# Folding the value bias into the output bias, and moving the value evacuation from the Vector engine to the Scalar engine

A Trainium2 kernel in raw Bass, reviewed for correctness before it was run.

## The reference

~~~python
import numpy as np
import jax
import jax.numpy as jnp
def _softmax(x, axis=-1):
    return jax.nn.softmax(x, axis=axis)
def _gelu(x):
    return jax.nn.gelu(x, approximate=True)
def _silu(x):
    return jax.nn.silu(x)
def _sigmoid(x):
    return jax.nn.sigmoid(x)
def _layernorm(x, axis=-1, eps=1e-05):
    m = jnp.mean(x, axis=axis, keepdims=True)
    v = jnp.var(x, axis=axis, keepdims=True)
    return (x - m) / jnp.sqrt(v + eps)
def _scatter_add(tgt, idx, src, axis=0):
    return tgt.at[idx].add(src)
def _segment_sum(src, seg, n):
    return jax.ops.segment_sum(src, seg, n)
kernel_name = 'mk_macaron_d1_jaxref_r8_245403'
def setup_inputs(seed: int=0):
    np.random.seed(seed)
    _w = jnp.asarray
    def _L0_attn_setup():
        import jax, jax.numpy as jnp
        import numpy as np
        HIDDEN = 128
        N_HEADS = 16
        D_HEAD = HIDDEN // N_HEADS
        def _rope(q, k):
            B, H, N, d = q.shape
            inv_freq = 1.0 / 10000.0 ** (jnp.arange(0, d, 2, dtype=jnp.float32) / d)
            pos = jnp.arange(N, dtype=jnp.float32)
            thetas = pos[:, None] * inv_freq[None, :]
            cos, sin = (jnp.cos(thetas), jnp.sin(thetas))
            def rot(x):
                xp = x.reshape(B, H, N, d // 2, 2)
                xx, xy = (xp[..., 0], xp[..., 1])
                rx = xx * cos - xy * sin
                ry = xx * sin + xy * cos
                return jnp.stack([rx, ry], axis=-1).reshape(B, H, N, d)
            return (rot(q), rot(k))
        key = jax.random.key(seed)
        ks = jax.random.split(key, 9)
        B, N, Hd = (4, 256, HIDDEN)
        s = 1.0 / np.sqrt(Hd)
        return {'x': jax.random.normal(ks[0], (B, N, Hd), jnp.float32), 'Wq': jax.random.normal(ks[1], (Hd, Hd), jnp.float32) * s, 'bq': jax.random.normal(ks[2], (Hd,), jnp.float32) * 0.02, 'Wk': jax.random.normal(ks[3], (Hd, Hd), jnp.float32) * s, 'bk': jax.random.normal(ks[4], (Hd,), jnp.float32) * 0.02, 'Wv': jax.random.normal(ks[5], (Hd, Hd), jnp.float32) * s, 'bv': jax.random.normal(ks[6], (Hd,), jnp.float32) * 0.02, 'Wo': jax.random.normal(ks[7], (Hd, Hd), jnp.float32) * s, 'bo': jax.random.normal(ks[8], (Hd,), jnp.float32) * 0.02}
    _L0_attn_in = _L0_attn_setup()
    def _L0_ffn_setup():
        import jax, jax.numpy as jnp
        import numpy as np
        EPS = 1e-05
        def _quantize(W):
            gamma = jnp.mean(jnp.abs(W))
            return jnp.clip(jnp.round(W / (gamma + EPS)), -1.0, 1.0)
        key = jax.random.key(seed)
        k_x, k_w1, k_b1, k_w2, k_b2 = jax.random.split(key, 5)
        n_embd = 128
        d_ff = 4 * n_embd
        B, S = (4, 512)
        bound1 = 1.0 / np.sqrt(n_embd)
        bound2 = 1.0 / np.sqrt(d_ff)
        x = jax.random.normal(k_x, (B, S, n_embd), dtype=jnp.float32)
        W1 = jax.random.uniform(k_w1, (d_ff, n_embd), jnp.float32, -bound1, bound1)
        b1 = jax.random.uniform(k_b1, (d_ff,), jnp.float32, -bound1, bound1)
        W2 = jax.random.uniform(k_w2, (n_embd, d_ff), jnp.float32, -bound2, bound2)
        b2 = jax.random.uniform(k_b2, (n_embd,), jnp.float32, -bound2, bound2)
        return {'x': x, 'W1': W1, 'b1': b1, 'W2': W2, 'b2': b2}
    _L0_ffn_in = _L0_ffn_setup()
    _d = {'L0_attn_x': _L0_attn_in['x'], 'L0_attn_Wq': _L0_attn_in['Wq'], 'L0_attn_bq': _L0_attn_in['bq'], 'L0_attn_Wk': _L0_attn_in['Wk'], 'L0_attn_bk': _L0_attn_in['bk'], 'L0_attn_Wv': _L0_attn_in['Wv'], 'L0_attn_bv': _L0_attn_in['bv'], 'L0_attn_Wo': _L0_attn_in['Wo'], 'L0_attn_bo': _L0_attn_in['bo'], 'L0_ffn_W1': _L0_ffn_in['W1'], 'L0_ffn_b1': _L0_ffn_in['b1'], 'L0_ffn_W2': _L0_ffn_in['W2'], 'L0_ffn_b2': _L0_ffn_in['b2']}
    _x0 = _d['L0_attn_x']
    _d['L0_attn_x'] = jax.random.normal(jax.random.fold_in(jax.random.key(seed), 1), (8, 512, 128), dtype=_x0.dtype)
    del _x0
    return _d
def reference(L0_attn_x, L0_attn_Wq, L0_attn_bq, L0_attn_Wk, L0_attn_bk, L0_attn_Wv, L0_attn_bv, L0_attn_Wo, L0_attn_bo, L0_ffn_W1, L0_ffn_b1, L0_ffn_W2, L0_ffn_b2):
    def _L0_attn_ref(x, Wq, bq, Wk, bk, Wv, bv, Wo, bo):
        import jax, jax.numpy as jnp
        import numpy as np
        HIDDEN = 128
        N_HEADS = 16
        D_HEAD = HIDDEN // N_HEADS
        def _rope(q, k):
            B, H, N, d = q.shape
            inv_freq = 1.0 / 10000.0 ** (jnp.arange(0, d, 2, dtype=jnp.float32) / d)
            pos = jnp.arange(N, dtype=jnp.float32)
            thetas = pos[:, None] * inv_freq[None, :]
            cos, sin = (jnp.cos(thetas), jnp.sin(thetas))
            def rot(x):
                xp = x.reshape(B, H, N, d // 2, 2)
                xx, xy = (xp[..., 0], xp[..., 1])
                rx = xx * cos - xy * sin
                ry = xx * sin + xy * cos
                return jnp.stack([rx, ry], axis=-1).reshape(B, H, N, d)
            return (rot(q), rot(k))
        B, N, _ = x.shape
        H, d = (N_HEADS, D_HEAD)
        q = (x @ Wq.T + bq).reshape(B, N, H, d).transpose(0, 2, 1, 3)
        k = (x @ Wk.T + bk).reshape(B, N, H, d).transpose(0, 2, 1, 3)
        v = (x @ Wv.T + bv).reshape(B, N, H, d).transpose(0, 2, 1, 3)
        q, k = _rope(q, k)
        scores = jnp.einsum('bhnd,bhmd->bhnm', q, k) / jnp.sqrt(jnp.asarray(d, x.dtype))
        attn = jax.nn.softmax(scores, axis=-1)
        out = jnp.einsum('bhnm,bhmd->bhnd', attn, v)
        out = out.transpose(0, 2, 1, 3).reshape(B, N, H * d)
        return out @ Wo.T + bo
    def _L0_ffn_ref(x, W1, b1, W2, b2):
        import jax, jax.numpy as jnp
        import numpy as np
        EPS = 1e-05
        def _quantize(W):
            gamma = jnp.mean(jnp.abs(W))
            return jnp.clip(jnp.round(W / (gamma + EPS)), -1.0, 1.0)
        Wq1 = _quantize(W1)
        Wq2 = _quantize(W2)
        h = jax.nn.relu(jnp.einsum('bsd,fd->bsf', x, Wq1) + b1)
        out = jnp.einsum('bsf,df->bsd', h, Wq2) + b2
        return out
    x = L0_attn_x
    x = x + 0.5 * _L0_ffn_ref(_layernorm(x, axis=-1), L0_ffn_W1, L0_ffn_b1, L0_ffn_W2, L0_ffn_b2)
    x = x + _L0_attn_ref(_layernorm(x, axis=-1), L0_attn_Wq, L0_attn_bq, L0_attn_Wk, L0_attn_bk, L0_attn_Wv, L0_attn_bv, L0_attn_Wo, L0_attn_bo)
    x = x + 0.5 * _L0_ffn_ref(_layernorm(x, axis=-1), L0_ffn_W1, L0_ffn_b1, L0_ffn_W2, L0_ffn_b2)
    return x
_drawn_inputs = setup_inputs
def setup_inputs(seed=0):
    import zlib
    import numpy as np
    out = dict(_drawn_inputs(seed))
    spreads = {}
    factors = {'L0_attn_Wq': 8.0,
     'L0_attn_bq': 8.0,
     'L0_attn_Wk': 8.0,
     'L0_attn_bk': 8.0,
     'L0_attn_Wv': 7.37,
     'L0_attn_bv': 33.914,
     'L0_attn_Wo': 8.0,
     'L0_attn_bo': 200.0,
     'L0_ffn_b1': 8.0,
     'L0_ffn_b2': 59.625}
    for name, (base, spread) in spreads.items():
        noise = np.random.default_rng([zlib.crc32(name.encode()), seed]).standard_normal(out[name].shape)
        drawn = base * np.exp(spread * noise) if base else spread * noise
        out[name] = jnp.asarray(drawn.astype(out[name].dtype))
    for name, factor in factors.items():
        out[name] = (out[name] * factor).astype(out[name].dtype)
    return out
~~~

## The kernel before

This version passed the check below.

Parts that the change does not touch are left out, as marked.

~~~python
from contextlib import ExitStack
import numpy as np
import concourse.bass as bass
from concourse import mybir
ALU = mybir.AluOpType
ACT = mybir.ActivationFunctionType
AX_X = mybir.AxisListType.X
F32 = mybir.dt.float32
F32R = mybir.dt.float32r
F16 = mybir.dt.float16
BF16 = mybir.dt.bfloat16
P = 128
B, S, D = 8, 512, 128
H = 16
DH = D // H
F = 512
T = S // P
FT = F // P
QUAD = 4
NQ = H // QUAD
NPAIR = H // 2
PARTS = 2
PROD = PARTS * PARTS * DH
ROWS_EXP = 64
MAX_AT = ROWS_EXP - PARTS
ROWS_MAX = MAX_AT
STEPS = NPAIR * T
QSTEPS = 2 * T
ALL_STEPS = B * STEPS
ALL_QUADS = B * NQ
LEAD = 12
RING = 4
UNITS = 3
WIN = 48
ODD = 16
LN_EPS = 1e-5
Q_EPS = 1e-5
SCALE = float(DH) ** -0.5
STACK_LANDED = 16 * 4
ROPE_STEPS = 5
SPLIT_STEPS = 2
COLUMNS = [slice(32 * c, 32 * c + 32) for c in range(4)]
WHOLE = [slice(0, P)]
FIRST_CONST_DMAS = 4
LATE_CONST_DMAS = 4
AHEAD = {"ffn1": 4, "attn": 2, "k": 2, "q": 2, "v": 1, "out": -1, "ffn2": -1}
PE_FIRST = """
# ... lines 48 to 80 left out
PE_STEADY = """
# ... lines 82 to 114 left out
PLANS = [PE_FIRST] + [PE_STEADY] * (B - 1)
ACT_PLANS = PLANS
DVE_PLANS = PLANS
# ... lines 118 to 129 left out
USERS = [("max", k) for k in range(LEAD)]
COUNTS = {"max": LEAD, "exp": 0}
# ... lines 132 to 137 left out
USE_OF = {user: use for use, user in enumerate(USERS)}
def on(kind, b):
    return {"ffn1": b + 4 < B, "proj": b + 2 < B, "values": b + 1 < B, "post": b > 0}[kind]
OPEN_BANKS = {("ffn1_up", 0): (2, 3, 4, 5), ("ffn1_up", 1): (1, 3, 4, 1), ("ffn1_up", 2): (2, 3, 4, 2), ("ffn1_up", 3): (7, 0, 7, 0)}
# ... lines 142 to 145 left out
PROLOGUE = (first_ffn("T", 0, 1) + first_ffn("up", 0, 2) + first_ffn("down", 0, 6) + first_ffn("T", 1, 1)
# ... lines 147 to 149 left out
BESIDE_MAX = {0: first_ffn("down", 2, 0)[0:1], 1: first_ffn("down", 2, 0)[1:2], 2: first_ffn("down", 2, 0)[2:3],
# ... lines 151 to 153 left out
MAX_T_BEFORE = 9
OPEN_ACC = 7
OPEN_BANK = {use[0]: use[3] for use in PROLOGUE if use[0][0] in "qk"}
FILL = {("ffn1_up", 0, 0): 6, ("attn_T", 0, 0): 38, ("k", 0, 0): 3, ("ffn1_T", 0, 2): 8, ("ffn1_up", 0, 2): 8}
FILL_FIRST = 20
FILL_GAMMA = 20
FILL_BEFORE_EXP = 6
END_FILL_HEADS = 4
END_FILL_OUT = 4
END_FILL_NORM = 24
END_FILL_SPLIT = 8
END_FILL_HIDDEN = 6
def wait(engine, semaphore, value):
    if value > 0:
        engine.wait_ge(semaphore, value)
def macaron_layer(nc, x, wqk, bqk, wv, bv, wo, bo, w1, b1, w2, b2, ident, rope_cos, rope_sin, out):
    with ExitStack() as ctx:
        def sb(name, shape, dt=F32):
            return ctx.enter_context(nc.sbuf_tensor(name, shape, dt))
        def psum(name, shape, dt=F32):
            return ctx.enter_context(nc.psum_tensor(name, shape, dt))
        def sem(name):
            return ctx.enter_context(nc.semaphore(name))
# ... lines 177 to 179 left out
        k_stack = sb("k_stack", [P, 2, NPAIR, S], F32R)
        v_heads = sb("v_heads", [P, 2, T * NPAIR, WIN])
        hidden = sb("hidden", [P, FT, S])
        w1_raw = sb("w1_raw", [P, F])
        w2_raw = sb("w2_raw", [P, FT, D])
        w1_q = sb("w1_q", [P, F], F16)
        w2_q = sb("w2_q", [P, FT, D])
        w_proj = sb("w_proj", [P, 6, D])
        b1_col = sb("b1_col", [P, FT])
        bqk_col = sb("bqk_col", [P, 4])
        rows = sb("rows", [P, 3, D])
        b2_half = sb("b2_half", [P, 1, D])
        bv_rows = sb("bv_rows", [P, T, D])
        ident_f = sb("ident_f", [P, P])
        ones_f = sb("ones_f", [P, P])
        cos_t = sb("cos_t", [P, S])
        sin_t = sb("sin_t", [P, S])
        abs_sum = sb("abs_sum", [P, 2])
        thr = sb("thr", [P, 3, 2])
        minus_half = sb("minus_half", [P, T])
        normed = {n: sb(f"normed_{n}", [P, T, D]) for n in ("ffn1", "attn", "ffn2")}
        stats = {n: sb(f"stats_{n}", [P, T, 6]) for n in normed}
        mean_var = {n: sb(f"mean_var_{n}", [P, T, 2]) for n in normed}
        var_eps = {n: sb(f"var_eps_{n}", [P, T]) for n in normed}
        rstd = {n: sb(f"rstd_{n}", [P, T]) for n in normed}
# ... lines 205 to 226 left out
        scratch = {n: nc.dram_tensor(f"{n}_scratch", [2, PARTS, PARTS, P, S], F32, kind="Internal").ap() for n in "qk"}
        s_x = [sem(f"x_landed_{j}") for j in range(B)]
        s_ident = sem("ident_landed")
        s_w1 = sem("w1_landed")
        s_w2 = sem("w2_landed")
        s_b1 = sem("b1_landed")
        s_const = sem("q_k_rope_consts_landed")
        s_late = sem("v_out_consts_landed")
        s_minus_half = sem("minus_half_set")
        s_ones = sem("ones_set")
        s_row_sign = sem("row_sign_ready")
        s_still = sem("still_rows_ready")
        s_rows_landed = [sem(f"stack_rows_landed_{k}") for k in ("even_first", "even_second", "odd_first", "odd_second")]
        s_v_fill = sem("v_heads_filled_with_constants")
        s_bv = sem("bv_rows_ready")
        s_b2 = sem("b2_landed")
        s_b2h = sem("b2_half_ready")
        s_abs = sem("abs_sum_ready")
        s_gamma = sem("gamma_in_psum")
        s_thr = sem("thresholds_done")
        s_wq = sem("weights_quantised")
        s_stats = {n: sem(f"stats_done_{n}") for n in normed}
        s_var = {n: sem(f"var_ready_{n}") for n in normed}
        s_vareps = {n: sem(f"var_eps_ready_{n}") for n in normed}
        s_rstd = {n: sem(f"rstd_ready_{n}") for n in normed}
        s_normed = {n: sem(f"normed_{n}_ready") for n in normed}
        s_xb = {n: sem(f"xb_{n}_ready") for n in xb}
# ... lines 254 to 310 left out
        s_end_y = sem("end_y_ready")
        def bank_of(b):
            if b == OPEN_ACC:
                return heads_acc[:]
# ... lines 315 to 337 left out
            return {"attn_T": s_xT, "v": s_v, "out_T": s_outT, "out": s_x2,
                    "ffn1_down": s_x1, "ffn2_down": s_y}[name], index + 1
        def stacked(j, g):
            if j == 0 and g == 0:
                return s_stack_first, STACK_LANDED
            return s_stack[2 * (j % 2) + g // 2], (j // 2 + 1) * STACK_LANDED
        last = B - 1
        ends = [slice(h * T // 2, (h + 1) * T // 2) for h in range(2)]
        end_columns = [slice(h * S // 2, (h + 1) * S // 2) for h in range(2)]
        def end_up_bank(h, f):
            return bank_of(1 + 2 * h + f // 2)[:, f % 2 * (S // 2):(f % 2 + 1) * (S // 2)]
        block = ctx.enter_context(nc.Block())
        def batch_rows(j):
            return resid[:, j * T:(j + 1) * T, :]
        def ln_apply(engine, n, j):
            engine.wait_ge(s_rstd[n], j + 1)
            wait(engine, s_T[n], j)
            for t in range(T):
                engine.tensor_scalar(normed[n][:, t, :], resid[:, j * T + t, :], mean_var[n][:, t, 0:1],
                                     rstd[n][:, t:t + 1], ALU.subtract, ALU.mult).then_inc(s_normed[n], 1)
        def rotate_begin(engine, n, j):
            done = j * ROPE_STEPS
            engine.wait_ge(s_qk[n], j)
            wait(engine, s_rope[n], done)
            engine.tensor_tensor(rope_a[n][:], qk[n][:], cos_t[:], ALU.mult).then_inc(s_rope[n], 1)
        def rotate_end(engine, n, j):
# ... lines 364 to 366 left out
            engine.wait_ge(s_rope[n], done + 2)
            engine.tensor_tensor(rope_a[n][:], rope_a[n][:], rope_b[n][:], ALU.add).then_inc(s_rope[n], 1)
        def rope_parts(engine, n, j):
            done = j * ROPE_STEPS
            engine.wait_ge(s_rope[n], done + 3)
            wait(engine, s_scratch[n], j * 16 * PARTS)
            engine.tensor_scalar(qk_parts[n][:, 0, :], rope_a[n][:], 1.0, 0.0, ALU.mult, ALU.add).then_inc(s_rope[n], 1)
            engine.wait_ge(s_rope[n], done + 4)
            engine.tensor_tensor(qk_parts[n][:, 1, :], rope_a[n][:], qk_parts[n][:, 0, :].bitcast(F32),
                                 ALU.subtract).then_inc(s_rope[n], 1)
        @block.sync
        def _(sp):
            def load_x(j):
                sp.dma_start(batch_rows(j), x[j].rearrange("(p t) d -> p t d", t=T)).then_inc(s_x[j], 16)
            load_x(0)
            sp.dma_start(ident_f[:], ident).then_inc(s_ident, 16)
            sp.dma_start(rows[:, 2, :], b2.partition_broadcast(P)).then_inc(s_b2, 16)
            sp.dma_start(b1_col[:], b1).then_inc(s_b1, 16)
            load_x(1)
            sp.dma_start(w_proj[:, 0:4, :], wqk.rearrange("n p d -> p n d")).then_inc(s_const, 16)
            sp.dma_start(bqk_col[:], bqk).then_inc(s_const, 16)
            sp.dma_start(cos_t[:], rope_cos).then_inc(s_const, 16)
            sp.dma_start(sin_t[:], rope_sin).then_inc(s_const, 16)
            for n, w in enumerate((wv, wo)):
                sp.dma_start(w_proj[:, 4 + n, :], w).then_inc(s_late, 16)
            for n, bias in enumerate((bv, bo)):
                sp.dma_start(rows[:, n, :], bias.partition_broadcast(P)).then_inc(s_late, 16)
            load_x(2)
            load_x(3)
            def set_rows(slot):
                for half in range(2):
                    hs = slice(half * NPAIR // 2, (half + 1) * NPAIR // 2)
                    for e in range(2):
                        part = slice(64 * e + PROD, 64 * e + ROWS_EXP)
                        for tile, still in ((k_stack, still_rows[64 + PROD:P, :]), (q_stack, still_rows[PROD:64, :])):
                            sp.dma_start(tile[part, slot, hs, :].bitcast(F32),
                                         still.unsqueeze(1).to_broadcast([ROWS_EXP - PROD, NPAIR // 2, S]))\
                              .then_inc(s_rows_landed[2 * slot + half], 16)
            sp.wait_ge(s_still, 2)
            set_rows(0)
            for j in range(4, B):
                load_x(j)
            def swap(n, j):
                sp.wait_ge(s_qk[n], j)
                sp.dma_start(qk_swap[n][0:P // 2, :], qk[n][P // 2:P, :]).then_inc(s_swap[n], 16)
                sp.dma_start(qk_swap[n][P // 2:P, :], qk[n][0:P // 2, :]).then_inc(s_swap[n], 16)
            def to_scratch(n, j):
                if j > 1:
                    sp.wait_ge(*stacked(j - 2, 1))
                    sp.wait_ge(*stacked(j - 2, NQ - 1))
                for c in range(PARTS):
                    sp.wait_ge(s_rope[n], j * ROPE_STEPS + ROPE_STEPS - PARTS + c + 1)
                    to = scratch[n][j % 2, c, :, :, :] if n == "q" else scratch[n][j % 2, :, c, :, :]
                    part = qk_parts[n][:, c, :].bitcast(F32).unsqueeze(1).to_broadcast([P, PARTS, S])
                    sp.dma_start(to.rearrange("c p t -> p c t"), part).then_inc(s_scratch[n], 16)
            def stack(j, hs, landed):
                for n in "qk":
                    sp.wait_ge(s_scratch[n], (j + 1) * 16 * PARTS)
                wait(sp, s_scoresT, (j - 1) * STEPS)
                for e in range(2):
                    for n, tile in (("k", k_stack), ("q", q_stack)):
# ... lines 428 to 430 left out
            def max_row(quad):
                g = quad % NQ
                sp.wait_ge(s_maxT, quad + 1)
                for e in range(2):
                    sp.dma_start(q_stack[64 * e + MAX_AT:64 * e + ROWS_EXP, quad // NQ % 2, g * 2:(g + 1) * 2, :].bitcast(F32),
                                 max_T[e * PARTS * QSTEPS:(e + 1) * PARTS * QSTEPS, :]).then_inc(s_maxrow, 16)
            to_scratch("k", 0)
            to_scratch("q", 0)
# ... lines 439 to 443 left out
            for b in range(B + 1):
# ... lines 445 to 461 left out
                if 0 < b < B:
                    sp.wait_ge(s_y, b)
                    sp.dma_start(out[b - 1].rearrange("(p t) d -> p t d", t=T), batch_rows(b - 1)).then_inc(s_stored, 16)
                if on("proj", b):
                    swap("k", b + 2)
# ... lines 467 to 470 left out
            for h, ts in enumerate(ends):
                sp.wait_ge(s_end_y, h + 1)
                sp.dma_start(out[last].rearrange("(p t) d -> p t d", t=T)[:, ts, :], batch_rows(last)[:, ts, :]).then_inc(s_stored, 16)
            sp.wait_ge(s_stored, 16 * (B + 1))
        @block.tensor
        def _(pe):
            def scores_of(k):
# ... lines 478 to 482 left out
                if r == 0:
                    pe.wait_ge(*stacked(*divmod(quad, NQ)))
                    if quad < 2 * NQ and quad % 2 == 0:
                        pe.wait_ge(s_rows_landed[quad // 2], STACK_LANDED)
# ... lines 487 to 509 left out
            def values(burst):
# ... lines 511 to 517 left out
                for j in range(QUAD):
                    at = (kt * 2 + half) * QUAD + j
                    mm = pe.matmul(heads_acc[32 * j:32 * j + 32, :], v_heads[:, b % 2, at, ODD * odd:ODD * odd + 32],
                                   probs[:, burst % RING, j, :], start=(kt == 0 and not odd), stop=(kt == T - 1 and odd == 1))
                mm.then_inc(s_pv, 1)
            held = [None] * 8
            def side_work(use, tiles=COLUMNS):
# ... lines 525 to 558 left out
                elif name.endswith("_swapped"):
                    pe.wait_ge(s_xT, index + 1)
                    pe.matmul(to, w_proj[:, 2 + "qk".index(name[0]), :], x_T[:], start=True, stop=True).then_inc(s_swap_psum[name[0]], 1)
                elif name in ("v", "out"):
                    lhs, w = (x_T, 4) if name == "v" else (attn_T, 5)
                    pe.wait_ge(s_xT if name == "v" else s_outT, index + 1)
                    for t in range(T):
                        for cols in tiles:
                            mm = pe.matmul(to[cols, t * P:(t + 1) * P], lhs[:, t * P + cols.start:t * P + cols.stop],
                                           w_proj[:, w, :], start=True, stop=True)
                    mm.then_inc(s_v_psum if name == "v" else s_out_psum, 1)
                elif name.endswith("_up"):
                    pe.wait_ge(s_lo[which], index + 1)
# ... lines 572 to 592 left out
            pe.wait_ge(s_abs, 2)
            pe.matmul(side[:, 0:2], ones_f[:], abs_sum[:], start=True, stop=True).then_inc(s_gamma, 1)
            fill(FILL_GAMMA)
            pe.wait_ge(s_ident, 16)
            for use in PROLOGUE:
                if use[:3] == ("ffn1_up", 0, 0):
                    pe.wait_ge(s_wq, 1)
                if use[:3] == ("ffn1_down", 0, 0):
                    pe.wait_ge(s_wq, 2)
                if use[0] == "k":
                    pe.wait_ge(s_const, 16 * FIRST_CONST_DMAS)
                if use[0] == "v":
                    pe.wait_ge(s_late, 16 * LATE_CONST_DMAS)
                fill(FILL.get(use[:3], 0))
                side_work(use, WHOLE)
            for k in range(LEAD):
                if k < UNITS:
                    for bank in (5 - 2 * k, 6 - 2 * k):
                        if held[bank] is not None:
                            pe.wait_ge(*bank_taken(*held[bank]))
                            held[bank] = None
                if k == MAX_T_BEFORE:
                    side_work(("max_T", 0, 0, OPEN_ACC))
                scores_of(k)
                for use in BESIDE_MAX.get(k, ()):
                    side_work(use, WHOLE)
            pe.wait_ge(*bank_taken(*held[OPEN_ACC]))
            fill(FILL_BEFORE_EXP)
# ... lines 621 to 676 left out
                    for f in range(FT):
                        mm = pe.matmul(bank_of(5 + h)[:, n * P:(n + 1) * P], hidden[:, f, t * P:(t + 1) * P], w2_q[:, f, :],
                                       start=(f == 0), stop=(f == FT - 1))
                mm.then_inc(s_end_down, 1)
        @block.scalar
        def _(act):
            def side_part(use):
                if use is None:
                    return
                name, arg, index, b = use
                of = bank_of(b)
                which = name.split("_")[0]
                if name == "max_T":
                    act.wait_ge(s_maxT_psum, index + 1)
                    wait(act, s_maxrow, index * 32)
                    act.activation(max_T[:], of[0:2 * PARTS * QSTEPS, 0:P], ACT.Copy).then_inc(s_maxT, 1)
                elif name == "attn_T":
                    act.wait_ge(s_T["attn"], index + 1)
                    act.activation(x_T[:], of, ACT.Copy).then_inc(s_xT, 1)
                elif name in ("ffn1_T", "ffn2_T"):
                    act.wait_ge(s_T[which], index + 1)
                    act.activation(x_hi[:], of, ACT.Copy).then_inc(s_hi[which], 1)
                elif name in ("q", "k") and index > 0:
                    act.wait_ge(s_qk_psum[name], index + 1)
                    wait(act, s_rope[name], index * ROPE_STEPS)
                    n = "qk".index(name)
                    act.activation(qk[name][:], of, ACT.Identity, bias=bqk_col[:, n:n + 1]).then_inc(s_qk[name], 1)
                elif name.endswith("_up"):
                    act.wait_ge(s_up[which], index * FT + (arg + 1))
                    act.activation(hidden[:, arg, :], of, ACT.Relu, bias=b1_col[:, arg:arg + 1]).then_inc(s_hid[which], 1)
                elif name == "out_T":
                    act.wait_ge(s_outT_psum, index + 1)
                    act.activation(attn_T[:], of, ACT.Copy).then_inc(s_outT, 1)
            def exps(n):
                burst, pp = divmod(n, 2)
                if pp == 0:
                    wait(act, s_pv, burst - RING + 1)
                act.wait_ge(s_scoresT, n + 1)
                act.activation(probs[:, burst % RING, 2 * pp:2 * pp + 2, :], unit_of(USE_OF["exp", n]), ACT.Exp,
                               scale=SCALE).then_inc(s_exp, 1)
            def take_heads(half):
                act.wait_ge(s_pv, (half + 1) * 2 * T)
                wait(act, s_headsT, half)
                act.activation(heads[:], heads_acc[:], ACT.Copy).then_inc(s_heads, 1)
            act.dma_start(w1_raw[:], w1).then_inc(s_w1, 16)
            act.dma_start(w2_raw[:], w2.rearrange("(n p) d -> p n d", p=P)).then_inc(s_w2, 16)
# ... lines 723 to 727 left out
            def first_part(n):
                act.wait_ge(s_rope[n], 3)
                act.activation(qk_parts[n][:, 0, :], rope_a[n][:], ACT.Copy).then_inc(s_rope[n], 1)
            act.wait_ge(s_row_sign, 1)
            for at, scale in ((slice(64 + PROD, P), -1.0), (slice(PROD, 64), 0.0)):
# ... lines 733 to 747 left out
            for use in work(ACT_PLANS):
# ... lines 749 to 753 left out
                else:
                    side_part(use)
            act.wait_ge(s_pv, B * NQ * T)
            act.wait_ge(s_headsT, B * 2 - 1)
            for h, cols in enumerate(end_columns):
                act.activation(heads[:, cols], heads_acc[:, cols], ACT.Copy).then_inc(s_end_heads, 1)
            act.wait_ge(s_out_psum, B - 1)
            for h, cols in enumerate(end_columns):
                act.wait_ge(s_end_outT_psum, h + 1)
                act.activation(attn_T[:, cols], bank_of(2 + h)[:, 0:S // 2], ACT.Copy).then_inc(s_end_outT, 1)
            act.wait_ge(s_up["ffn2"], (B - 1) * FT)
            for h, cols in enumerate(end_columns):
                act.wait_ge(s_end_T, h + 1)
                act.activation(x_hi[:, cols], bank_of(6 - 6 * h)[:, 0:S // 2], ACT.Copy).then_inc(s_end_hi, 1)
            act.wait_ge(s_down["ffn2"], B - 1)
            for h, cols in enumerate(end_columns):
# ... lines 770 to 774 left out
        def _(dve):
            def ln_stats(n, j):
                if n == "ffn1":
                    dve.wait_ge(s_x[j], 16)
                else:
                    dve.wait_ge(s_x1 if n == "attn" else s_x2, j + 1)
                wait(dve, s_var[n], j * T)
                for t in range(T):
                    dve.bn_stats(stats[n][:, t, :], resid[:, j * T + t, :]).then_inc(s_stats[n], 1)
                dve.wait_ge(s_stats[n], (j + 1) * T)
                wait(dve, s_normed[n], j * T)
                for t in range(T):
                    dve.bn_aggr(mean_var[n][:, t, :], stats[n][:, t, :]).then_inc(s_var[n], 1)
            def max_of(k):
# ... lines 789 to 792 left out
                if r == 0:
                    wait(dve, s_split, (quad - 1) * SPLIT_STEPS)
                dve.tensor_reduce(maxima[:, quad % 2, :, r], unit_of(USE_OF["max", k]), AX_X, ALU.max).then_inc(s_max, 1)
            def side_part(use):
# ... lines 797 to 799 left out
                which = name.split("_")[0]
                if name == "heads_T":
                    half = index * 2 + arg
                    per_head = bank_of(b).rearrange("p (t h c) -> p t h c", t=T, c=ODD)
                    dve.wait_ge(s_headsT, half + 1)
                    dve.reciprocal(sums_inv[:], per_head[:, :, :, DH]).then_inc(s_inv, 1)
                    dve.wait_ge(s_inv, half + 1)
                    dve.tensor_tensor(attn_out[:, :, arg, :].rearrange("p t (h c) -> p t h c", c=DH), per_head[:, :, :, 0:DH],
                                      sums_inv[:].unsqueeze(3).to_broadcast([P, T, NPAIR, DH]), ALU.mult).then_inc(s_attn, 1)
                elif name in ("ffn1_T", "ffn2_T"):
                    dve.wait_ge(s_hi[which], index + 1)
                    dve.tensor_tensor(x_lo[:], bank_of(b), x_hi[:], ALU.subtract).then_inc(s_lo[which], 1)
                elif name == "v":
                    dve.wait_ge(s_v_psum, index + 1)
                    wait(dve, s_pv, (index - 1) * (NQ * T))
                    to = v_heads[:, index % 2, :, :].rearrange("p h (k c) -> p h k c", c=ODD)[:, :, 0:3:2, 0:DH]
                    dve.tensor_tensor(to, bank_of(b).rearrange("p (h k c) -> p h k c", k=2, c=DH),
                                      bv_rows[:].rearrange("p t (h k c) -> p (t h) k c", k=2, c=DH), ALU.add).then_inc(s_v, 1)
                elif name == "out":
                    dve.wait_ge(s_out_psum, index + 1)
                    dve.wait_ge(s_xb["out"], index + 1)
                    dve.tensor_tensor(batch_rows(index), tokens_of(b), xb["out"][:], ALU.add).then_inc(s_x2, 1)
                elif name.endswith("_down") and arg == T - 1:
                    dve.wait_ge(s_down[which], index + 1)
                    dve.wait_ge(s_xb[which], index + 1)
                    dve.tensor_tensor(batch_rows(index), tokens_of(b), xb[which][:], ALU.add)\
                       .then_inc(s_x1 if which == "ffn1" else s_y, 1)
            dve.memset(ones_f[:], 1.0).then_inc(s_ones, 1)
            dve.memset(minus_half[:], -0.5).then_inc(s_minus_half, 1)
            def open_ln(n, j):
                ln_stats(n, j)
                ln_apply(dve, n, j)
            def rotate_whole(n):
                dve.wait_ge(s_qk_psum[n], 1)
                at = "qk".index(n)
                dve.scalar_tensor_tensor(out=rope_a[n][:], in0=bank_of(OPEN_BANK[n]), scalar=bqk_col[:, at:at + 1], in1=cos_t[:],
                                         op0=ALU.add, op1=ALU.mult).then_inc(s_rope[n], 1)
            def rotate_swapped(n):
                dve.wait_ge(s_swap_psum[n], 1)
                at = 2 + "qk".index(n)
                dve.scalar_tensor_tensor(out=rope_b[n][:], in0=bank_of(OPEN_BANK[n + "_swapped"]), scalar=bqk_col[:, at:at + 1],
                                         in1=sin_t[:], op0=ALU.add, op1=ALU.mult).then_inc(s_rope[n], 1)
            def rotate_sum(n):
                dve.wait_ge(s_rope[n], 2)
                dve.tensor_tensor(rope_a[n][:], rope_a[n][:], rope_b[n][:], ALU.add).then_inc(s_rope[n], 1)
            def second_part(n):
                dve.wait_ge(s_rope[n], 4)
# ... lines 847 to 850 left out
            dve.tensor_reduce(row_sign[:], ident_f[:].rearrange("p (e c) -> p e c", e=2)[:, :, MAX_AT:ROWS_EXP],
                              mybir.AxisListType.XY, ALU.add).then_inc(s_row_sign, 1)
            dve.wait_ge(s_gamma, 1)
            dve.tensor_scalar(thr[:, 0, :], side[:, 0:2], 1.0 / (F * D), Q_EPS, ALU.mult, ALU.add).then_inc(s_thr, 1)
            dve.wait_ge(s_thr, 1)
            dve.tensor_scalar(thr[:, 1, :], thr[:, 0, :], 0.5, None, ALU.mult).then_inc(s_thr, 1)
            dve.tensor_scalar(thr[:, 2, :], thr[:, 0, :], -0.5, None, ALU.mult).then_inc(s_thr, 1)
            dve.wait_ge(s_thr, 3)
            dve.tensor_scalar(is_low, w1_raw[:], thr[:, 2, 0:1], None, ALU.is_lt).then_inc(s_thr, 1)
            ln_apply(dve, "ffn1", 0)
            dve.wait_ge(s_thr, 4)
            dve.scalar_tensor_tensor(out=w1_q[:], in0=w1_raw[:], scalar=thr[:, 1, 0:1], in1=is_low,
                                     op0=ALU.is_gt, op1=ALU.subtract).then_inc(s_wq, 1)
            side_part(("ffn1_T", 0, 0, 1))
            dve.wait_ge(s_wq, 1)
            w2_flat = w2_raw[:].rearrange("p n d -> p (n d)")
            dve.tensor_scalar(is_low, w2_flat, thr[:, 2, 1:2], 0.5, ALU.is_lt, ALU.mult).then_inc(s_thr, 1)
            dve.tensor_scalar(is_high, w2_flat, thr[:, 1, 1:2], 0.5, ALU.is_gt, ALU.mult).then_inc(s_thr, 1)
            dve.wait_ge(s_thr, 6)
            dve.tensor_tensor(w2_q[:].rearrange("p n d -> p (n d)"), is_high, is_low, ALU.subtract).then_inc(s_wq, 1)
            open_ln("ffn1", 1)
            dve.wait_ge(s_b2, 16)
            dve.tensor_scalar(b2_half[:], rows[:, 2:3, :], 0.5, None, ALU.mult).then_inc(s_b2h, 1)
            dve.wait_ge(s_late, 16 * LATE_CONST_DMAS)
            dve.tensor_copy(bv_rows[:], rows[:, 0:1, :].to_broadcast([P, T, D])).then_inc(s_bv, 1)
            side_part(("ffn1_down", T - 1, 0, 6))
            open_ln("attn", 0)
            side_part(("ffn1_T", 0, 1, 1))
            dve.wait_ge(s_const, 16 * FIRST_CONST_DMAS)
            rotate_whole("k")
            rotate_swapped("k")
            rotate_sum("k")
            rotate_whole("q")
            second_part("k")
            rotate_swapped("q")
            rotate_sum("q")
            second_part("q")
            dve.wait_ge(s_v_fill, 2)
            dve.wait_ge(s_bv, 1)
            side_part(("v", 0, 0, 5))
            open_ln("ffn1", 2)
            side_part(("ffn1_down", T - 1, 1, 6))
            side_part(("ffn1_T", 0, 2, 1))
            ln_stats("attn", 1)
            for k in range(LEAD):
                max_of(k)
                if k == 0:
                    ln_stats("ffn1", 3)
                if k == 2:
                    ln_apply(dve, "ffn1", 3)
                for use in BESIDE_MAX.get(k - 1, ()):
                    side_part(use)
            side_part(BESIDE_MAX[LEAD - 1][-1])
# ... lines 904 to 914 left out
            for h, ts in enumerate(ends):
                dve.wait_ge(s_end_headsT, h + 1)
                per_head = bank_of(h)[:, 0:S // 2].rearrange("p (t h c) -> p t h c", t=T // 2, c=ODD)
                dve.reciprocal(sums_inv[:, ts, :], per_head[:, :, :, DH]).then_inc(s_end_inv, 1)
                dve.wait_ge(s_end_inv, h + 1)
                dve.tensor_tensor(attn_out[:, ts, 1, :].rearrange("p t (h c) -> p t h c", c=DH), per_head[:, :, :, 0:DH],
# ... lines 921 to 924 left out
            for h, ts in enumerate(ends):
                dve.wait_ge(s_end_out, h + 1)
                dve.tensor_tensor(batch_rows(last)[:, ts, :], bank_of(4 + h)[:, 0:S // 2].rearrange("p (t d) -> p t d", d=D),
                                  xb["out"][:, ts, :], ALU.add).then_inc(s_end_x2, 1)
                dve.wait_ge(s_end_x2, h + 1)
                for t in range(ts.start, ts.stop):
# ... lines 931 to 941 left out
            for h, cols in enumerate(end_columns):
                dve.wait_ge(s_end_hi, h + 1)
                dve.tensor_tensor(x_lo[:, cols], bank_of(6 - 6 * h)[:, 0:S // 2], x_hi[:, cols], ALU.subtract).then_inc(s_end_lo, 1)
            dve.wait_ge(s_down["ffn2"], last)
            for h, cols in enumerate(end_columns):
# ... lines 947 to 951 left out
            for h, ts in enumerate(ends):
                dve.wait_ge(s_end_down, h + 1)
                dve.tensor_tensor(batch_rows(last)[:, ts, :], bank_of(5 + h)[:, 0:S // 2].rearrange("p (t d) -> p t d", d=D),
                                  xb["ffn2"][:, ts, :], ALU.add).then_inc(s_end_y, 1)
        @block.gpsimd
        def _(pool):
            def ln_rstd(n, j):
                pool.wait_ge(s_var[n], (j + 1) * T)
                wait(pool, s_rstd[n], j)
                pool.tensor_scalar(var_eps[n][:], mean_var[n][:, :, 1], LN_EPS, None, ALU.add).then_inc(s_vareps[n], 1)
                pool.wait_ge(s_vareps[n], j + 1)
                wait(pool, s_normed[n], j * T)
                pool.tensor_tensor(rstd[n][:], var_eps[n][:], minus_half[:], ALU.pow).then_inc(s_rstd[n], 1)
            def add_bias(n, j):
                before, used, bias = {"ffn1": (None, s_x1, b2_half[:]), "out": (s_x1, s_x2, rows[:, 1:2, :]),
                                      "ffn2": (s_x2, s_y, b2_half[:])}[n]
                if before is None:
                    pool.wait_ge(s_x[j], 16)
                else:
                    pool.wait_ge(before, j + 1)
                wait(pool, used, j)
                pool.tensor_tensor(xb[n][:], batch_rows(j), bias.to_broadcast([P, T, D]), ALU.add).then_inc(s_xb[n], 1)
            def split_max(quad):
                pool.wait_ge(s_max, (quad + 1) * QSTEPS)
                wait(pool, s_maxT_psum, quad)
                whole = maxima[:, quad % 2, :, :]
                pool.tensor_scalar(max_parts[:, :, 0, :], whole, 1.0, 0.0, ALU.mult, ALU.add).then_inc(s_split, 1)
                pool.wait_ge(s_split, quad * SPLIT_STEPS + 1)
                pool.tensor_tensor(max_parts[:, :, 1, :], whole, max_parts[:, :, 0, :].bitcast(F32),
                                   ALU.subtract).then_inc(s_split, 1)
            pool.memset(v_heads[:], 0.0).then_inc(s_v_fill, 1)
            pool.wait_ge(s_v_fill, 1)
            pool.memset(v_heads[:].rearrange("p b h w -> p (b h) w")[:, :, DH:WIN:2 * ODD], 1.0).then_inc(s_v_fill, 1)
            pool.wait_ge(s_minus_half, 1)
            ln_rstd("ffn1", 0)
            ln_rstd("ffn1", 1)
            pool.wait_ge(s_b2h, 1)
            pool.wait_ge(s_bv, 1)
            add_bias("ffn1", 0)
            ln_rstd("attn", 0)
            pool.wait_ge(s_normed["attn"], T)
            add_bias("ffn1", 1)
            ln_rstd("ffn1", 2)
            add_bias("ffn1", 2)
            ln_rstd("attn", 1)
            ln_rstd("ffn1", 3)
            ln_apply(pool, "attn", 1)
            add_bias("ffn1", 3)
            split_max(0)
            ln_rstd("ffn1", 4)
            ln_apply(pool, "ffn1", 4)
            rotate_begin(pool, "k", 1)
            for b in range(B):
                if on("values", b):
                    rotate_end(pool, "k", b + 1)
                    if b == 0:
                        split_max(1)
                    rope_parts(pool, "k", b + 1)
                    rotate_begin(pool, "q", b + 1)
                if on("post", b):
                    add_bias("out", b - 1)
                if b > 0:
                    split_max(b * NQ + 1)
                if on("values", b):
                    rotate_end(pool, "q", b + 1)
# ... lines 1017 to 1042 left out
            for h, ts in enumerate(ends):
                pool.wait_ge(s_end_var, ts.stop)
                pool.tensor_scalar(var_eps["ffn2"][:, ts], mean_var["ffn2"][:, ts, 1], LN_EPS, None, ALU.add).then_inc(s_end_vareps, 1)
                pool.wait_ge(s_end_vareps, h + 1)
                pool.tensor_tensor(rstd["ffn2"][:, ts], var_eps["ffn2"][:, ts], minus_half[:, ts], ALU.pow).then_inc(s_end_rstd, 1)
            pool.wait_ge(s_end_x2, 2)
            pool.wait_ge(s_y, last)
            pool.tensor_tensor(xb["ffn2"][:], batch_rows(last), b2_half[:].to_broadcast([P, T, D]), ALU.add).then_inc(s_end_xb, 1)
def kernel(**inputs):
    import concourse.bacc as bacc
# ... lines 1053 to 1076 left out
    args = [nc.dram_tensor(f"in_{n}", a.shape, mybir.dt.from_np(a.dtype), kind="ExternalInput").ap()
            for n, a in arrays.items()]
    out = nc.dram_tensor("out_y", (B, S, D), F32, kind="ExternalOutput").ap()
# ... lines 1080 to 1083 left out
~~~

## The change

Softmax rows sum to one, so the value bias passes through attention unchanged and can be added after the output projection as bv @ Wo.T. The kernel computes that product once in the opening with one matmul of a broadcast bias column against the output weights. It adds bo to form `bo_all`, which then serves as the bias of the attention residual. With no bias left to add, evacuating the values becomes a plain copy: the Vector engine does it for batch 0 and the Scalar engine for later batches, which relieves the Vector engine.

~~~diff
--- before.py
+++ after.py
@@ -188,9 +188,11 @@
         b1_col = sb("b1_col", [P, FT])
         bqk_col = sb("bqk_col", [P, 4])
         rows = sb("rows", [P, 3, D])
         b2_half = sb("b2_half", [P, 1, D])
-        bv_rows = sb("bv_rows", [P, T, D])
+        bv_col = sb("bv_col", [P, 1])
+        bv_across = sb("bv_across", [P, D])
+        bo_all = sb("bo_all", [P, 1, D])
         ident_f = sb("ident_f", [P, P])
         ones_f = sb("ones_f", [P, P])
         cos_t = sb("cos_t", [P, S])
         sin_t = sb("sin_t", [P, S])
@@ -237,9 +239,11 @@
         s_row_sign = sem("row_sign_ready")
         s_still = sem("still_rows_ready")
         s_rows_landed = [sem(f"stack_rows_landed_{k}") for k in ("even_first", "even_second", "odd_first", "odd_second")]
         s_v_fill = sem("v_heads_filled_with_constants")
-        s_bv = sem("bv_rows_ready")
+        s_bv_across = sem("bv_across_ready")
+        s_bv_out = sem("bv_times_wo_in_psum")
+        s_bo_all = sem("output_biases_ready")
         s_b2 = sem("b2_landed")
         s_b2h = sem("b2_half_ready")
         s_abs = sem("abs_sum_ready")
         s_gamma = sem("gamma_in_psum")
@@ -346,8 +350,10 @@
         end_columns = [slice(h * S // 2, (h + 1) * S // 2) for h in range(2)]
         def end_up_bank(h, f):
             return bank_of(1 + 2 * h + f // 2)[:, f % 2 * (S // 2):(f % 2 + 1) * (S // 2)]
         block = ctx.enter_context(nc.Block())
+        def v_to(j):
+            return v_heads[:, j % 2, :, :].rearrange("p h (k c) -> p h k c", c=ODD)[:, :, 0:3:2, 0:DH]
         def batch_rows(j):
             return resid[:, j * T:(j + 1) * T, :]
         def ln_apply(engine, n, j):
             engine.wait_ge(s_rstd[n], j + 1)
@@ -388,10 +394,10 @@
             sp.dma_start(cos_t[:], rope_cos).then_inc(s_const, 16)
             sp.dma_start(sin_t[:], rope_sin).then_inc(s_const, 16)
             for n, w in enumerate((wv, wo)):
                 sp.dma_start(w_proj[:, 4 + n, :], w).then_inc(s_late, 16)
-            for n, bias in enumerate((bv, bo)):
-                sp.dma_start(rows[:, n, :], bias.partition_broadcast(P)).then_inc(s_late, 16)
+            sp.dma_start(bv_col[:], bv.rearrange("(p o) -> p o", o=1)).then_inc(s_late, 16)
+            sp.dma_start(rows[:, 1, :], bo.partition_broadcast(P)).then_inc(s_late, 16)
             load_x(2)
             load_x(3)
             def set_rows(slot):
                 for half in range(2):
@@ -604,8 +610,13 @@
                 if use[0] == "v":
                     pe.wait_ge(s_late, 16 * LATE_CONST_DMAS)
                 fill(FILL.get(use[:3], 0))
                 side_work(use, WHOLE)
+                if use[0] == "v":
+                    pe.wait_ge(s_bv_across, 1)
+                    pe.matmul(heads_acc[:, S // 2:S // 2 + D], bv_across[:], w_proj[:, 5, :], start=True, stop=True)\
+                      .then_inc(s_bv_out, 1)
+            pe.wait_ge(s_bo_all, 1)
             for k in range(LEAD):
                 if k < UNITS:
                     for bank in (5 - 2 * k, 6 - 2 * k):
                         if held[bank] is not None:
@@ -685,9 +696,13 @@
                     return
                 name, arg, index, b = use
                 of = bank_of(b)
                 which = name.split("_")[0]
-                if name == "max_T":
+                if name == "v" and index > 0:
+                    act.wait_ge(s_v_psum, index + 1)
+                    wait(act, s_pv, (index - 1) * (NQ * T))
+                    act.activation(v_to(index), of.rearrange("p (h k c) -> p h k c", k=2, c=DH), ACT.Copy).then_inc(s_v, 1)
+                elif name == "max_T":
                     act.wait_ge(s_maxT_psum, index + 1)
                     wait(act, s_maxrow, index * 32)
                     act.activation(max_T[:], of[0:2 * PARTS * QSTEPS, 0:P], ACT.Copy).then_inc(s_maxT, 1)
                 elif name == "attn_T":
@@ -808,14 +823,11 @@
                                       sums_inv[:].unsqueeze(3).to_broadcast([P, T, NPAIR, DH]), ALU.mult).then_inc(s_attn, 1)
                 elif name in ("ffn1_T", "ffn2_T"):
                     dve.wait_ge(s_hi[which], index + 1)
                     dve.tensor_tensor(x_lo[:], bank_of(b), x_hi[:], ALU.subtract).then_inc(s_lo[which], 1)
-                elif name == "v":
+                elif name == "v" and index == 0:
                     dve.wait_ge(s_v_psum, index + 1)
-                    wait(dve, s_pv, (index - 1) * (NQ * T))
-                    to = v_heads[:, index % 2, :, :].rearrange("p h (k c) -> p h k c", c=ODD)[:, :, 0:3:2, 0:DH]
-                    dve.tensor_tensor(to, bank_of(b).rearrange("p (h k c) -> p h k c", k=2, c=DH),
-                                      bv_rows[:].rearrange("p t (h k c) -> p (t h) k c", k=2, c=DH), ALU.add).then_inc(s_v, 1)
+                    dve.tensor_copy(v_to(index), bank_of(b).rearrange("p (h k c) -> p h k c", k=2, c=DH)).then_inc(s_v, 1)
                 elif name == "out":
                     dve.wait_ge(s_out_psum, index + 1)
                     dve.wait_ge(s_xb["out"], index + 1)
                     dve.tensor_tensor(batch_rows(index), tokens_of(b), xb["out"][:], ALU.add).then_inc(s_x2, 1)
@@ -871,9 +883,9 @@
             open_ln("ffn1", 1)
             dve.wait_ge(s_b2, 16)
             dve.tensor_scalar(b2_half[:], rows[:, 2:3, :], 0.5, None, ALU.mult).then_inc(s_b2h, 1)
             dve.wait_ge(s_late, 16 * LATE_CONST_DMAS)
-            dve.tensor_copy(bv_rows[:], rows[:, 0:1, :].to_broadcast([P, T, D])).then_inc(s_bv, 1)
+            dve.tensor_copy(bv_across[:], bv_col[:].to_broadcast([P, D])).then_inc(s_bv_across, 1)
             side_part(("ffn1_down", T - 1, 0, 6))
             open_ln("attn", 0)
             side_part(("ffn1_T", 0, 1, 1))
             dve.wait_ge(s_const, 16 * FIRST_CONST_DMAS)
@@ -885,10 +897,11 @@
             rotate_swapped("q")
             rotate_sum("q")
             second_part("q")
             dve.wait_ge(s_v_fill, 2)
-            dve.wait_ge(s_bv, 1)
             side_part(("v", 0, 0, 5))
+            dve.wait_ge(s_bv_out, 1)
+            dve.tensor_tensor(bo_all[:, 0, :], heads_acc[:, S // 2:S // 2 + D], rows[:, 1, :], ALU.add).then_inc(s_bo_all, 1)
             open_ln("ffn1", 2)
             side_part(("ffn1_down", T - 1, 1, 6))
             side_part(("ffn1_T", 0, 2, 1))
             ln_stats("attn", 1)
@@ -962,9 +975,9 @@
                 pool.wait_ge(s_vareps[n], j + 1)
                 wait(pool, s_normed[n], j * T)
                 pool.tensor_tensor(rstd[n][:], var_eps[n][:], minus_half[:], ALU.pow).then_inc(s_rstd[n], 1)
             def add_bias(n, j):
-                before, used, bias = {"ffn1": (None, s_x1, b2_half[:]), "out": (s_x1, s_x2, rows[:, 1:2, :]),
+                before, used, bias = {"ffn1": (None, s_x1, b2_half[:]), "out": (s_x1, s_x2, bo_all[:]),
                                       "ffn2": (s_x2, s_y, b2_half[:])}[n]
                 if before is None:
                     pool.wait_ge(s_x[j], 16)
                 else:
@@ -985,9 +998,8 @@
             pool.wait_ge(s_minus_half, 1)
             ln_rstd("ffn1", 0)
             ln_rstd("ffn1", 1)
             pool.wait_ge(s_b2h, 1)
-            pool.wait_ge(s_bv, 1)
             add_bias("ffn1", 0)
             ln_rstd("attn", 0)
             pool.wait_ge(s_normed["attn"], T)
             add_bias("ffn1", 1)
@@ -1000,8 +1012,9 @@
             split_max(0)
             ln_rstd("ffn1", 4)
             ln_apply(pool, "ffn1", 4)
             rotate_begin(pool, "k", 1)
+            pool.wait_ge(s_bo_all, 1)
             for b in range(B):
                 if on("values", b):
                     rotate_end(pool, "k", b + 1)
                     if b == 0:
~~~

## The check

The check is the build for the chip, then a run in the instruction-level simulator with its race detector on. The run must end, and the outputs must be finite and agree with the reference within bounds. The ways it can end:

A. it passes
B. a data race: two accesses to the same memory (SBUF, PSUM or DRAM) that nothing orders, a PSUM bank conflict among them
C. a semaphore race: a wait that different increments can meet, or an increment or clear that is not ordered with a wait and can change what the wait sees
D. deadlock or hang: instructions wait on each other for ever, whether the build finds the cycle, the simulator stops, or the run times out
E. NaN or inf turns up in an output or on the way
F. wrong values: finite, but they differ from the reference by more than the check allows
G. a read of memory that was never written or still holds another tile's data, or an access out of bounds
H. the build refuses the kernel: no space, an operand or instruction that the hardware rules do not allow, or a check of the builder such as low-precision accumulation
I. the chip stops the program with an error

## The review, before the run

**Algebra and layout: safe.** `bv_across[k, m] = bv[k]`, so the matmul against `w_proj[:, 5, :]` gives sum_k bv[k]·wo[k, n] on every partition. Feature order agrees. V is read as `(h k c)`, with pair `at = (kt * 2 + half) * QUAD + j`. `attn_out[:, :, arg, :]` holds (half, 2j+odd, c), which is the same order. `sums_inv` normalises exactly, so the bias passes through.

**Late constants: safe.** wv, wo, bv and bo still make four DMAs, 64 against `16 * LATE_CONST_DMAS`. PE waits for this before v, and DVE before writing `bv_across`. `rows[:, 0, :]` is no longer written, and no shown line reads it.

**`bo_all`: safe for its consumer.** DVE writes it. Pool runs `pool.wait_ge(s_bo_all, 1)` before its batch loop, ahead of every shown `add_bias("out", …)`. Dropping Pool's `s_bv` wait loses nothing, because `b2_half` has `s_b2h`.

**`s_v` from two engines: safe.** DVE raises it to 1 for batch 0, then raises `s_bo_all`. PE waits for that before the max loop, so it cannot issue v(1) earlier. ACT's increment waits on `s_v_psum >= 2`, so the order is fixed. The same chain orders Pool's fill of `v_heads` before ACT's first write.

**`v_heads` reuse: safe.** ACT waits for `s_pv >= (index - 1) * 16`, so batch index-2 has been consumed. This wait now sits in ACT's stream in front of later exps. It could deadlock only if v came before the last values of the previous batch in the plan. `take_heads` already waits for the same count, so this is a small risk.

**Operands: safe.** The ACT copy has three free dims, as the DVE form had. `tensor_tensor` for `bo_all` takes one PSUM and one SBUF input. SBUF use shrinks. Batch 0 falls through ACT's chain, and later batches fall through DVE's.

**PSUM bank 7: least trusted.** The product goes to `heads_acc[:, S // 2:S // 2 + D]`, and DVE reads it there. `fill` is not shown, but several signs say that its dummy matmuls write `heads_acc`:
- `fill(FILL_BEFORE_EXP)` stands directly behind the wait that frees `held[OPEN_ACC]`.
- The fill after gamma cannot use `side`, which DVE is reading.
- The shown end-phase work uses banks 0 to 6 and leaves 7 free.
- Starting at column 256 looks like stepping around a 256-column fill.

`FILL` contains `("ffn1_T", 0, 2): 8`. That transpose needs `normed` of batch 2. DVE makes it in `open_ln("ffn1", 2)`, after `side_part(("v", 0, 0, 5))`, so on PE it must follow v or the old version would have hung. These eight fills therefore come after the bias product.

The loop calls `fill(...)` before `side_work(use, WHOLE)`, hence before the wait on `s_normed`. The other new wait, `pe.wait_ge(s_bo_all, 1)`, comes only after the whole prologue. Between the product and these fills, PE can meet waits on ACT, or on DVE work up to the v copy. None of these covers the DVE instruction that reads `heads_acc`. The fills of `("ffn1_up", 0, 2)` are ordered, since the transpose before them waits for later DVE work.

So a PE write and a DVE read of bank 7, on all partitions, have no order. The Trainium skill's PSUM page says different engines collide on the same bank and quadrant even at disjoint columns, so the column offset is no protection. If the fill spans the full bank, the bytes overlap as well. The end phase gives each half its own bank, which suggests the rule is enforced here.

The change would be safe if `fill` targets another bank or if the detector compares only bytes. The banks of q and k are also hidden. A q or k tile in bank 7 would be a second hazard, because the product does not consult `held[7]`.

Numerics: `bv` is about 0.7 in scale and everything is fp32, so reordering the additions is harmless.

Chances: A 37, B 49, C 3, D 5, E 1, F 2, G 1, H 2, I 0.

Forecast: B

## The result

The version failed with a data race.

~~~text
PsumBankConflict: PSUM bank conflict (core 0): PE WRITE(heads_acc) and the earlier DVE READ(heads_acc) both use PSUM bank 6, partitions 0-31, and nothing orders them: the earlier instruction is DVE instruction #62 and engine PE is only synchronized with DVE instructions through #59. Two engines may not access one 2048-byte PSUM bank within the same 32-partition quadrant at the same time, reads included and whether or not their bytes overlap (here partitions 0-127 on DVE and 0-127 on PE): the bank is one single-ported RAM per partition and the hardware does not arbitrate. On trn2 the NEFF runs to completion and NRT reports TRAINIUM_NC_ERROR_TYPE_PSUM_COLLISION (NRT_EXEC_COMPLETED_WITH_ERR, code 1004), a colliding read can return corrupted data and a colliding Activation or DVE write is mostly dropped; measured for every pairing of a PE write, an Activation read or write and a DVE read or write in one block, clean across quadrants and across banks. Order the two with a semaphore wait, or put them on different banks. (neuron-cc's scheduler fences such pairs, in a pass concourse does not run; Tile serializes the accesses to each PSUM bank.)
Prior Instruction I-6127 : DVE TensorTensor wait:S[bv_times_wo_in_psum]>=1 out=[dt.float32@bo_all_set:[[128, 128], [1, 128]]] in=[dt.float32@heads_acc_set+256:[[512, 128], [1, 128]], dt.float32@rows_set+128:[[384, 128], [1, 128]]] op=AluOpType.add  update:S[output_biases_ready]++1
Current Instruction I-643 :  PE Matmult out=[dt.float32@heads_acc_set:[[512, 128], [1, 256]]] in=[dt.bfloat16@ones_f_set:[[256, 128], [1, 256]], dt.bfloat16@ones_f_set:[[256, 128], [1, 128]]] start_tensor_calc=True stop_tensor_calc=True tile_size=(128, 128) tile_position=(0, 0) 
~~~

## The repair

A later version passed the same check. Against the failing version:

~~~diff
--- before.py
+++ after.py
@@ -603,25 +603,26 @@
             for use in PROLOGUE:
                 if use[:3] == ("ffn1_up", 0, 0):
                     pe.wait_ge(s_wq, 1)
                 if use[:3] == ("ffn1_down", 0, 0):
                     pe.wait_ge(s_wq, 2)
                 if use[0] == "k":
                     pe.wait_ge(s_const, 16 * FIRST_CONST_DMAS)
                 if use[0] == "v":
                     pe.wait_ge(s_late, 16 * LATE_CONST_DMAS)
+                if use[:3] == ("ffn1_T", 0, 2):
+                    pe.wait_ge(s_bo_all, 1)
                 fill(FILL.get(use[:3], 0))
                 side_work(use, WHOLE)
                 if use[0] == "v":
                     pe.wait_ge(s_bv_across, 1)
                     pe.matmul(heads_acc[:, S // 2:S // 2 + D], bv_across[:], w_proj[:, 5, :], start=True, stop=True)\
                       .then_inc(s_bv_out, 1)
-            pe.wait_ge(s_bo_all, 1)
             for k in range(LEAD):
                 if k < UNITS:
                     for bank in (5 - 2 * k, 6 - 2 * k):
                         if held[bank] is not None:
                             pe.wait_ge(*bank_taken(*held[bank]))
                             held[bank] = None
                 if k == MAX_T_BEFORE:
                     side_work(("max_T", 0, 0, OPEN_ACC))
                 scores_of(k)
~~~

## Which parts matter

Each of these was run through the same check:

- only the part of the repair at lines 612 to 612 (from `fill(FILL.get(use[:3], 0))`) of the failing version: passed the check
- only the part of the repair at lines 618 to 618 (from `pe.wait_ge(s_bo_all, 1)`) of the failing version: failed with a data race, as before

## Why

The change adds a new matmul into `heads_acc[:, S // 2:S // 2 + D]`, columns 256 to 383, straight after the prologue use named "v". DVE then reads those columns in `dve.tensor_tensor(bo_all[:, 0, :], heads_acc[:, S // 2:S // 2 + D], rows[:, 1, :], ALU.add).then_inc(s_bo_all, 1)`. That instruction waits for `s_bv_out`, so the write is ordered before the read. The fault lies in what PE does next.

After the product, PE runs on through the prologue. Its only wait on `s_bo_all` is `pe.wait_ge(s_bo_all, 1)`, which stands after the whole `for use in PROLOGUE:` loop. Before it, the loop still calls `fill(FILL.get(use[:3], 0))`, and `FILL` holds `("ffn1_T", 0, 2): 8`.

The tool names the PE instruction: a `Matmult` whose two inputs are both `ones_f`, writing `heads_acc_set` with 256 columns from the start of each row. That is a dummy fill matmul.

Use `("ffn1_T", 0, 2)` comes after v in PE order. Its transpose needs batch 2's `normed`, which DVE makes after the v copy and after `bo_all`. In the other order, PE and DVE would wait on each other.

The fill is called before `side_work(use, WHOLE)`, so the wait for `normed` comes too late to order it. The message says the same in numbers: the read is DVE instruction #62, and PE is synchronised with DVE only through #59.

The bytes do not overlap: columns 0 to 255 are written and columns 256 to 383 are read. The conflict is over the bank, because both instructions use all 128 partitions of one 2048-byte bank.

The insertion cures it: for `use[:3] == ("ffn1_T", 0, 2)`, PE now waits for `s_bo_all` before the fill. The reading DVE instruction itself raises that semaphore, so the fills cannot start until the read is complete. This is real ordering, not a silenced check.

The wait does not hang. The PE work that DVE needs to reach `bo_all` comes earlier in PE's stream, the v result and the product last. The run with only this part passed.

Removing the old `pe.wait_ge(s_bo_all, 1)` has nothing to do with the cure. On its own it failed with a data race, as before. With the insertion in place the old wait is redundant, since PE has already passed the same value earlier in its stream.

Because the insertion alone passes, the check found no other unordered access to this bank. That covers any use between the product and the new wait, and the q and k tiles.

The evidence does not show whether the two accesses would overlap in time. The arithmetic of the change is not at fault: the run with only the insertion passed.

## On a chip

Yes, if the two instructions overlap in time. The Trainium skill's page on the Partial Sum Buffer reports that a TensorE write and a VectorE access on one bank and quadrant raise a collision error even at disjoint columns, with status 1004, and that colliding readers mostly get wrong data. Here the reader produces `bo_all`, which is added in every batch's attention residual; whether the overlap occurs in practice is not shown.

## The review in hindsight

The review forecast B and found the pair: PE's fills for `("ffn1_T", 0, 2)` against the DVE read that makes `bo_all`. Two steps decided it. The first placed that use after v, because otherwise the old version would have hung. The second saw that `fill(...)` precedes `side_work(use, WHOLE)` and that the new PE wait comes only after the prologue. It also stated that the column offset of 256 gives no protection, and the message bears this out.

One sign offered for the fill's target was inaccurate: "The shown end-phase work uses banks 0 to 6 and leaves 7 free". The end phase begins with ACT copying `heads_acc[:, cols]`, so the bank is free only after those copies.

The review's "bank 7" is the kernel's own index, the argument of `bank_of`. The tool calls the physical bank 6.

The suspected second hazard from a q or k tile did not appear in the run with only the insertion.

## What to carry to other kernels

When a change borrows part of a PSUM bank, list every instruction that touches that bank, dummy warm-up matmuls included, and order each against the new write and the new read. Disjoint columns give two engines no protection within one bank and quadrant. A wait protects nothing ahead of it in the engine's stream, so place it before that engine's first later access to the bank. In a loop that issues filler ahead of the real work, the real work's waits do not cover the filler issued before them.
